# A change to a kernel

A Trainium2 kernel in raw Bass. Each change is traced through the code before it is run; then its result is given, and at the end why.

## The inputs

From the reference program:

~~~python
kernel_name = 'mk_recurrent_d2_jaxref_r8_048c99'
~~~

The reference program's inputs, by name, type and shape:

~~~text
L0_attn_x: float32 [8, 256, 256]
L0_attn_Wq: float32 [256, 256]
L0_attn_bq: float32 [256]
L0_attn_Wk: float32 [256, 256]
L0_attn_bk: float32 [256]
L0_attn_Wv: float32 [256, 256]
L0_attn_bv: float32 [256]
L0_attn_Wo: float32 [256, 256]
L0_attn_bo: float32 [256]
L0_ffn_router_weight: float32 [8, 256]
L0_ffn_gate_up_proj: float32 [8, 352, 256]
L0_ffn_down_proj: float32 [8, 256, 176]
L0_ffn_sh_gate_w: float32 [704, 256]
L0_ffn_sh_up_w: float32 [704, 256]
L0_ffn_sh_down_w: float32 [256, 704]
L0_ffn_shared_gate_w: float32 [1, 256]
L1_attn_w_qkv: float32 [256, 768]
L1_attn_b_qkv: float32 [768]
L1_attn_w_proj: float32 [256, 256]
L1_attn_b_proj: float32 [256]
L1_ffn_gate_w: float32 [16, 256]
L1_ffn_w1: bfloat16 [16, 176, 256]
L1_ffn_w2: bfloat16 [16, 256, 176]
L1_ffn_w3: bfloat16 [16, 176, 256]
L1_ffn_sw1: bfloat16 [352, 256]
L1_ffn_sw2: bfloat16 [256, 352]
L1_ffn_sw3: bfloat16 [352, 256]
~~~

## The kernel

This version passes the check below. Parts that the changes do not touch are left out, as marked.

~~~python
from contextlib import ExitStack
import concourse.bass as bass
from concourse import mybir
F32 = mybir.dt.float32
F32R = mybir.dt.float32r
BF16 = mybir.dt.bfloat16
F16 = mybir.dt.float16
U32 = mybir.dt.uint32
ALU = mybir.AluOpType
ACT = mybir.ActivationFunctionType
AX = mybir.AxisListType
ds = bass.ds
P = 128
D = 256
KT = D // P
SEQ = 256
CH = 512
TPC = CH // P
H, HD = 16, 16
VO = P + H // 2
EPS_LN, EPS_Z = 1e-5, 1e-6
E0, E1 = 8, 16
G0, G1 = E0 + 1, E1 + 1
PARTS = 3
WCOLS = 2 * KT * P + D
C_ID = 0
C_DCOL = C_ID + P
C_DROW = C_DCOL + SEQ // P
C_BD = C_DROW + SEQ
C_IOTA = C_BD + P
C_POS = C_IOTA + E1
C_SLOPE = C_POS + SEQ
C_EPS = C_SLOPE + H // 2
N_CF = C_EPS + 1
COUNT_BANK = (6, 3)
MAX_BANK, PROJECT_BANK, TAIL_BANK = 7, (3, 6), 3
EARLY_BANK = 7
EARLY = {13: 0, 14: 1, 15: 2, 16: 3}
BOUNDARY_BANK = {4: 0, 5: 1, 6: 2, 7: 6}
NSEQ = 8
SLOPE_ROW, MAX_ROW, ALL_ROWS, BLOCK_ROWS = 96, 99, 101, 109
INNER = 176
REST = slice(0, INNER - P)
REST_LOW = slice(64, 64 + INNER - P)
EXPERTS = (E0, E1)
ROWS = (E0 * INNER, E1 * INNER)
FULL = (ROWS[0] // P, ROWS[1] // P)
SHARED = (6, 3)
HALF = 64
UPPER = slice(HALF, P)
SLOTS = (2 * 2048 // P + E0 - 1, 2 * 2048 // P + E1 - 1)
PIECES = 6
XRING = 8
ROW = 264
UNUSED = 2 * 2048
YRING = 4
RETS = 8
ROUND = 8388608.0
def kv_bank(i, t):
    return 4 + 2 * t if i == 0 and t < 2 else 2 * (t % 2)
def after(n):
    return n + 1
def tile(L, n):
    return n + L * SLOTS[0]
def item(L, n):
    return n + L * 4 * SHARED[0]
def chunk(L, n):
    return n + L * 4
def half(L, n):
    return n + L * 8
def token(L, n):
    return n + L * 16
def once(L, n):
    return n + L
def landings(L, j, ring, total):
    return 16 * (j // ring + 1 + L * len(range(j % ring, total, ring)))
def projected(u):
    return 4 * (u // 2 + 2) + 2 * (u % 2) if u < 4 else None
def column(h):
    return 2 * (h % 8) + h // 8
def prime(eng, sems):
    for s in sems:
        eng.sem_inc(s, 1)
def n_tiles(rows):
    return -(-rows // P)
def two_block_kernel(nc, x_in, cf_in, cb_in, a0_in, c0_in, r0_in, w0_in, a1_in, c1_in, r1_in, w1_in, spread_in, out):
    NCH = x_in.shape[0] // CH
    NTOK = x_in.shape[0] // P
    NT = {0: w0_in.shape[0], 1: w1_in.shape[0]}
    MASKS = 2 * P
    VR = D + E1
    KVR = 2 * D + G0
    WO0 = 512 + KT * KVR
    WO1 = 1024 + KT * VR
    SMAX = max(SLOTS)
    slots_dram = [nc.dram_tensor(f"slots_{L}", (SLOTS[L] * P, (D, ROW)[L]), F32, kind="Internal").ap() for L in range(2)]
    parts_dram = nc.dram_tensor("projection_parts", (NCH, 2, 4, 2, HD, H, SEQ), BF16, kind="Internal").ap()
    slope_rows_dram = nc.dram_tensor("slope_rows", (MAX_ROW - SLOPE_ROW, H, SEQ), BF16, kind="Internal").ap()
    position_rows_dram = nc.dram_tensor("position_rows", (ALL_ROWS - SLOPE_ROW, H, SEQ), BF16, kind="Internal").ap()
    blocks_dram = nc.dram_tensor("block_rows", (2, BLOCK_ROWS - ALL_ROWS, SEQ), BF16, kind="Internal").ap()
    results_dram = nc.dram_tensor("results0", (SLOTS[0] * P, D), F32, kind="Internal").ap()
    returned_dram = nc.dram_tensor("results_by_token", (UNUSED + YRING * P, D), F32, kind="Internal").ap()
    with ExitStack() as ctx:
        def sb(name, shape, dt):
            return ctx.enter_context(nc.sbuf_tensor(name, shape, dt))
        def sem(name):
            return ctx.enter_context(nc.semaphore(name))
        def both(name):
            return sem(f"{name}_0"), sem(f"{name}_1")
        def ring(name, n):
            return [sem(f"{name}_{k}") for k in range(n)]
        PS = [ctx.enter_context(nc.psum_tensor(f"bank{b}", [P, 512], F32)) for b in range(8)]
# ... lines 113 to 120 left out
        xn_rows = sb("xn", [P, NTOK, ROW], F32)
        xn = xn_rows[:, :, 0:D]
# ... lines 123 to 160 left out
        def scope(outer):
            inner = ExitStack()
            return inner, lambda name, shape, dt: inner.enter_context(nc.sbuf_tensor(name, shape, dt))[:]
# ... lines 164 to 215 left out
        QS, KS = {}, {}
# ... lines 217 to 288 left out
        chosen_set, count_ps = sem("chosen"), sem("count_ps")
        slots_set, owners_set, scattered = sem("slots_set"), sem("owners_set"), both("rows_scattered")
        xg_landed, ys_stored = ring("slot_rows_landed", XRING), ring("result_rows_stored", YRING)
        rets_landed = ring("returned_rows_landed", RETS)
# ... lines 293 to 344 left out
        def piece_landed(n):
            return 16 * sum(len(piece(m)) for m in range(n % 2, n + 1, 2))
        def part_of(j, which):
            kind, half_ = j % 2, j % 4 // 2
            return parts[:, kind, 2 - which if kind else which, :, half_, :]
        def rest_of(j):
            return rest[1 if j < 4 else j % 2]
        def packed(k):
            return k % SHARED[0] == SHARED[0] - 1
        def gates_and_ups(a):
            return a[:, 0:2 * KT * P].rearrange("p (g k c) -> p k g c", g=2, k=KT)[:, :, :, 0:HALF]
        def side_by_side(a):
            return a[:, 0:KT * P].rearrange("p (k g c) -> p k g c", g=2, k=KT)
        def up_groups(k):
            return k - k // SHARED[0]
        def by_sequence(a):
            return a.rearrange("p (b n) -> p b n", b=2)
        @block.sync
        def _(sp):
            xv = x_in.rearrange("(t p) d -> p t d", p=P)
            def load_x(c, landed):
                sp.dma_start(x[:, c * TPC:(c + 1) * TPC, :], xv[:, c * TPC:(c + 1) * TPC, :]).then_inc(landed, 16)
# ... lines 367 to 386 left out
            def load_slots(L, j):
                sp.dma_start((xg, xg_rows)[L][:, j % XRING, :], slots_dram[L][j * P:(j + 1) * P, :])\
                  .then_inc(xg_landed[j % XRING], 16)
            def first_slots(L):
                sp.wait_ge(scattered[L], 16 * 2 * NTOK)
                for j in range(XRING):
                    load_slots(L, j)
# ... lines 394 to 425 left out
            def store_results(L, j):
                sp.wait_ge(ey_sb, tile(L, j + 1))
                sp.dma_start(results_dram[j * P:(j + 1) * P, :], ys[L][:, j % YRING, :])\
                  .then_inc(ys_stored[j % YRING], 16)
            def clear_slots(j):
                rows = slots_dram[1][j * P:(j + 1) * P, :]
                sp.dma_start(rows[:, 0:D], zrow[:]).then_inc(s_zeroed[1], 16)
                sp.dma_start(rows[:, D:ROW], unused_labels[:, j % YRING, :]).then_inc(s_zeroed[1], 16)
# ... lines 434 to 502 left out
            store_parts(1, 0)
            store_parts(1, 1)
            load_sequence(2)
            def load_gate_up(k):
                for g in range(2):
                    sp.dma_start(gu1[:, k, g, :].rearrange("p (n r) -> p n r", r=P),
                                 w1_in[0:FULL[1], :, (g * KT + k) * P:(g * KT + k + 1) * P].rearrange("n p r -> p n r"))\
                      .then_inc(s_gu, 16)
            load_sequence(3)
            for i in range(2, NCH):
                if i > 2:
                    load_sequence(2 * i - 1)
                store_parts(i, 0)
                store_parts(i, 1)
                load_sequence(2 * i)
                load_gate_up(i - 2)
            load_sequence(NSEQ - 1)
            w1_rows = w1_in.rearrange("n p c -> (n p) c")[0:ROWS[1], :].rearrange("(e i) c -> i e c", i=INNER)
            sp.wait_ge(st_ps, after(12 * (NSEQ - 2)))
            for n in range(4):
                e = slice(4 * n, 4 * n + 4)
                sp.dma_start(dn_stage[:, n, :, 0:D], w1_rows[0:P, e, 2 * KT * P:WCOLS]).then_inc(s_stage, 16)
                for rows in (REST, REST_LOW):
                    sp.dma_start(dn_stage[rows, n, :, D:2 * D], w1_rows[P:INNER, e, 2 * KT * P:WCOLS])\
                      .then_inc(s_stage, 16)
            first_slots(1)
            expert_rows(1)
            for n in range(YRING):
                sp.wait_ge(returned[n], 16 * len(range(n, SLOTS[1], YRING)))
            for c in range(NCH):
                for r in range(2):
                    row = r * NTOK * P + c * CH
                    sp.dma_start(rets1[:, TPC * c:TPC * c + TPC, r, :],
                                 returned_dram[row:row + CH, :].rearrange("(t p) d -> p t d", p=P))\
                      .then_inc(back_landed[c], 16)
            ov = out.rearrange("(n t p) d -> n p t d", p=P, t=2)
            for n in range(NTOK // 2):
                sp.wait_ge(x_done, half(1, n + 1))
                sp.dma_start(ov[n], x[:, 2 * n:2 * n + 2, :]).then_inc(s_out, 16)
            sp.wait_ge(s_out, 16 * NTOK // 2)
        @block.gpsimd
        def _(pool):
            pool.memset(zrow[:], 0.0).then_inc(s_zrow, 1)
            pool.memset(unused_labels[:], 0.0).then_inc(s_zrow, 1)
            pool.wait_ge(s_zrow, 2)
            pool.iota(unused_labels[:, :, 0].bitcast(U32), [[P, YRING]], base=UNUSED, channel_multiplier=1)\
                .then_inc(s_zrow, 1)
            pool.memset(labels, 0.0).then_inc(labels_set, 1)
            pool.memset(mneg[:], 0.0).then_inc(s_zero, 1)
            pool.memset(vo[:, :, :, P:VO], 1.0).then_inc(ones_set, 1)
            pool.memset(ones_t[:], 1.0).then_inc(consts_set, 1)
            pool.wait_ge(consts_set, 1)
            pool.affine_select(before_t[:], ones_t[:], [[1, P]], ALU.is_gt, 0.0, base=0, channel_multiplier=-1)\
                .then_inc(consts_set, 1)
            pool.memset(onesf[:], 1.0)
            pool.iota(counting[:], [[1, SMAX + 1]], base=0, channel_multiplier=0,
                      allow_small_or_imprecise_dtypes=True).then_inc(consts_set, 1)
            own_keys, later_keys = mT[0:BLOCK_ROWS - ALL_ROWS, :], mT[32:32 + BLOCK_ROWS - ALL_ROWS, :]
            pool.wait_ge(consts_set, 3)
            pool.memset(own_keys, 1.0).then_inc(rows_set, 1)
            pool.memset(later_keys, 0.0).then_inc(rows_set, 1)
            pool.wait_ge(rows_set, 1)
            pool.affine_select(own_keys, own_keys, [[1, SEQ]], ALU.is_ge, 0.0, base=0, channel_multiplier=-32)\
                .then_inc(rows_set, 1)
            pool.wait_ge(rows_set, 2)
            pool.affine_select(later_keys, later_keys, [[1, SEQ]], ALU.is_ge, -1e30, base=0, channel_multiplier=-32)\
                .then_inc(rows_set, 1)
            pool.wait_ge(rows_set, 4)
            pool.affine_select(own_keys, own_keys, [[-1, SEQ]], ALU.is_ge, 0.0, base=31, channel_multiplier=32)\
                .then_inc(rows_set, 1)
            def scatter_row(L, t, r):
                at = slot_of[:, r * NTOK + t:r * NTOK + t + 1]
                pool.indirect_dma_start(out=slots_dram[L], out_offset=bass.IndirectOffsetOnAxis(ap=at, axis=0),
                                        in_=(xn, xn_rows)[L][:, t, :], in_offset=None).then_inc(scattered[L], 16)
            def scatter(together):
                pool.wait_ge(slots_set, 1)
                pool.wait_ge(s_xn, NTOK)
                for n in range(2 * NTOK):
                    if n and n % together == 0:
                        pool.wait_ge(scattered[0], 16 * n)
                    scatter_row(0, n // 2, n % 2)
            def labels_of(r):
                if r:
                    pool.wait_ge(scattered[1], 16 * NTOK)
                else:
                    pool.wait_ge(slots_set, 2)
                    pool.wait_ge(s_xn, token(1, NTOK))
                    pool.wait_ge(s_zeroed[1], 32 * SLOTS[1])
                pool.wait_ge(labels_set, 2 * r + 1)
                pool.iota(labels[:, :, 0].bitcast(U32), [[P, NTOK]], base=r * NTOK * P,
                          channel_multiplier=1).then_inc(labels_set, 1)
                pool.wait_ge(labels_set, 2 * r + 2)
                pool.tensor_copy(labels[:, :, 1], share[:, :, r]).then_inc(labels_set, 1)
                pool.wait_ge(labels_set, 2 * r + 3)
            def scatter_two(n):
                if n % NTOK:
                    pool.wait_ge(scattered[1], 16 * n)
                else:
                    labels_of(n // NTOK)
                for k in (n, n + 1):
                    scatter_row(1, k % NTOK, k // NTOK)
            def zero_later_keys(bb, g):
                for part, (done, exps, queries_) in enumerate(((2, exps0, slice(0, P)), (3, exps1, slice(0, P)))):
                    pool.wait_ge(exd, after(12 * bb + 3 * g + done))
                    own = exps[:, g % 2, :, queries_]
                    pool.affine_select(own, own, [[0, 4], [1, P]], ALU.is_ge, 0.0, base=0, channel_multiplier=-1)\
                        .then_inc(exps_masked, 1)
            def low_part(j):
                pool.wait_ge(part_mid, after(j + 1))
                pool.wait_ge(part_low, after(j))
                if j == 6:
                    pool.wait_ge(x_done, 2 * NCH)
                if j == 4:
                    for t in range(NTOK - RETS, NTOK):
                        pool.wait_ge(rets_landed[t % RETS], 2 * landings(0, t, RETS, NTOK))
                pool.tensor_tensor(part_of(j, 2), by_sequence(rest_of(j)), part_of(j, 1), ALU.subtract)\
                    .then_inc(part_low, 1)
            def attention(u):
                for g in range(4):
                    zero_later_keys(u, g)
                    if u == 0 and g < 2:
                        low_part(6 + g)
                    if 3 <= u < 7:
                        scatter_two(2 * (4 * (u - 3) + g))
                    if u == NSEQ - 1 and g == 0:
                        pool.memset(dn1[1].bitcast(F32), 0.0).then_inc(dn_zero, 1)
            def gather(paced):
                for n in range(YRING):
                    pool.wait_ge(ys_stored[n], 16 * len(range(n, SLOTS[0], YRING)))
                for t in range(NTOK):
                    if t >= RETS:
                        pool.wait_ge(combined, t - RETS + 1)
                    if t and t % paced == 0:
                        pool.wait_ge(rets_landed[(t - 1) % RETS], 2 * landings(0, t - 1, RETS, NTOK))
                    for r in range(2):
                        at = slot_of[:, r * NTOK + t:r * NTOK + t + 1]
                        pool.indirect_dma_start(out=rets[0][:, t % RETS, r, :], out_offset=None, in_=results_dram,
                                                in_offset=bass.IndirectOffsetOnAxis(ap=at, axis=0))\
                            .then_inc(rets_landed[t % RETS], 16)
            pool.wait_ge(s_xn, NTOK)
            pool.memset(dnh0.bitcast(F32)[:, :, 1, :], 0.0).then_inc(s_zero, 1)
            pool.memset(dnl0.bitcast(F32)[:, :, 1, :], 0.0).then_inc(s_zero, 1)
            pool.wait_ge(s_zeroed[0], 16)
            scatter(8)
            pool.wait_ge(scattered[0], 16 * 2 * NTOK)
            pool.wait_ge(s_ps[0], 2 * NCH)
            pool.memset(hs0[:, :, INNER:D], 0.0).then_inc(pads_set, 1)
            pool.wait_ge(pads_set, 1)
            pool.wait_ge(biases_and_slopes_landed, 112)
            pool.memset(position_row[SLOPE_ROW:ALL_ROWS], 1.0).then_inc(rows_set, 1)
            pool.wait_ge(rows_set, 6)
            pool.tensor_copy(position_row[SLOPE_ROW:MAX_ROW], key_pos[SLOPE_ROW:MAX_ROW]).then_inc(rows_set, 1)
            pool.wait_ge(rows_set, 7)
            pool.wait_ge(slopes_set, 1)
            for a in range(2):
                ins = pool.tensor_copy(slope_row[SLOPE_ROW:MAX_ROW].rearrange("p (t r a) n -> p a t r n", r=2, a=2)[:, a],
                                       slopes[SLOPE_ROW:MAX_ROW, 5, :].rearrange("p (r a t) -> p a t r", r=2, a=2)[:, a]
                                       .unsqueeze(3).to_broadcast([3, H // 4, 2, 64]))
            ins.then_inc(rows_set, 1)
            pool.wait_ge(rows_set, 8)
            pool.wait_ge(s_a1, 16 * (4 + HD))
            for n in range(8):
                if n:
                    pool.wait_ge(columns_set, 2 * n)
                columns = a1[:, n * P:(n + 1) * P]
                pool.tensor_copy(by_head, columns).then_inc(columns_set, 1)
                pool.wait_ge(columns_set, 2 * n + 1)
                pool.tensor_copy(columns.rearrange("p (d h) -> p d h", d=HD),
                                 by_head.rearrange("p (h d) -> p d h", d=HD)).then_inc(columns_set, 1)
            pool.wait_ge(columns_set, 16)
            gather(4)
            pool.wait_ge(s_down, SHARED[0] * NCH)
            pool.memset(v1[:, :, :, HD:2 * HD], 1.0).then_inc(ones_set, 1)
            pool.wait_ge(ones_set, 2)
            low_part(4)
            low_part(5)
            for u in range(NSEQ):
                attention(u)
            pool.wait_ge(s_ps[1], after(NSEQ))
            pool.memset(hs1[:, :, INNER:D], 0.0).then_inc(pads_set, 1)
            for j in range(SLOTS[1]):
                pool.wait_ge(ey_sb, tile(1, j + 1))
                pool.indirect_dma_start(out=returned_dram,
                                        out_offset=bass.IndirectOffsetOnAxis(ap=return_rows[:, j % XRING, :], axis=0),
                                        in_=ys1[:, j % YRING, :], in_offset=None).then_inc(returned[j % YRING], 16)
        @block.tensor
        def _(pe):
            prime(pe, [s_ps[1], proj_ps, v_ps, sm_ps, mt_ps, st_ps, pv_ps, on_ps, at_ps])
            pe.wait_ge(s_cf, 16)
            def out_projection(L, bank, a, t0, w, acol):
                for t in range(2):
                    for m in range(2):
                        mm = pe.matmul(PS[bank][:, t * D:(t + 1) * D], a[:, m, (t0 + t) * P:(t0 + t + 1) * P],
                                       w[:, acol + m * D:acol + (m + 1) * D], start=(m == 0 and t == 0),
                                       stop=(m == 1), skip_group_check=True)
                mm.then_inc(s_ps[L], 1)
            def front(L, c, halves=range(KT)):
                banks = (6, 7) if L == 0 and c % 2 == 0 or L and c < 2 else (4, 5)
                if L and c == NCH - 1:
                    banks = (TAIL_BANK, TAIL_BANK)
                if 0 in halves and (L or c):
                    pe.wait_ge(s_xn, token(L, TPC * c + TPC))
                if L and c == 1:
                    pe.wait_ge(lg_read, c)
                    pe.wait_ge(part_rest, after(4))
                    pe.wait_ge(vbias_ready, 1)
                if L and c == 2:
                    pe.wait_ge(s_res, 2 * NCH)
                if L and c == NCH - 1 and 0 in halves:
                    pe.wait_ge(v_sb, after(1))
                    pe.wait_ge(lg_read, NCH - 1)
                for k in halves:
                    if L and c == NCH - 1 and k:
                        pe.wait_ge(xt_sb, half(1, 2 * c + 1))
                    elif L and c:
                        pe.wait_ge(xt_sb, half(L, 2 * c - 2 + k + 1))
                    elif c >= 2:
                        pe.wait_ge(xt_sb, half(L, 2 * c - 4 + k + 1))
                    for t in range(TPC):
                        if L == 0 and c == 0 and k == 0:
# ... lines 723 to 851 left out
            def y_bank(L, c, t):
                return PS[4 + 2 * (L * c % 2) + t // 2][:, (t % 2) * D:(t % 2 + 1) * D]
            def inner_rows(L, n):
                return UPPER if L == 0 and packed(n) else slice(0, P)
            def down_weights(L, n):
                if L:
                    return (shared_d[:, n, :],)
                rows = inner_rows(L, n)
                return swh[n][rows, 2 * KT * P:WCOLS], swl[n][rows, 2 * KT * P:WCOLS]
# ... lines 861 to 871 left out
            def add_second_results(c):
                pe.wait_ge(back_landed[c], 32)
                for t in range(TPC):
                    pe.matmul(y_bank(1, c, t), ident, rets1[:, TPC * c + t, 1, :], start=False, stop=False,
                              skip_group_check=True)
# ... lines 877 to 886 left out
            def shared(L, chunks, between, begun=False, amid=None):
                items = [SHARED[L] * c + n for c in chunks for n in range(SHARED[L])]
                if not begun:
                    shared_gates(L, items[0])
                waiting = None
                for k in items:
                    if k + 1 in items:
                        shared_gates(L, k + 1)
                    if amid:
                        amid(k)
                    if waiting is not None:
                        shared_down_low(L, waiting)
                    shared_down_high(L, k)
                    waiting = k
                    if k == items[-1] or L == 0 and k % SHARED[0] == SHARED[0] - 1:
                        shared_down_low(L, k)
                        waiting = None
                    between(k)
# ... lines 905 to 940 left out
                def weights(w, k):
                    if L:
                        return w[k].rearrange("p e d -> p (e d)")[:, ds(expert * D, D)]
                    return w.rearrange("p e k d -> p (e k d)")[:, ds(expert * (2 * D) + k * D, D)]
# ... lines 945 to 1025 left out
            def max_transposes(bb):
                pe.wait_ge(sm_read, after(12 * bb + 12))
                for qt in range(2):
                    mm = pe.transpose(PS[MAX_BANK][0:32, qt * P:(qt + 1) * P], mneg[:, qt, :], ident)
                mm.then_inc(mt_ps, 1)
# ... lines 1031 to 1076 left out
            def outputs(bb):
                pe.wait_ge(at_sb, after(bb + 1))
                out_projection(1, TAIL_BANK, aoT, 0, a1, 1024 + KT * VR)
            def value_bias():
                for m in range(2):
                    w0_ = WO1 + m * D
                    mm = pe.matmul(PS[EARLY_BANK][:, 0:D], c1[:, 4 + m:5 + m].to_broadcast([P, P]), a1[:, w0_:w0_ + D],
                                   start=(m == 0), stop=(m == 1))
                mm.then_inc(vbias_ps, 1)
# ... lines 1086 to 1108 left out
            def first_scores(k):
                if k == 22:
                    scores(0, 2)
                    scores(0, 3)
# ... lines 1113 to 1126 left out
            def attention(u):
                ahead, done = u + 1 < NSEQ, u >= 1
                j = projected(u)
                begun = done and projected(u - 1) is None
# ... lines 1131 to 1183 left out
                if ahead:
                    max_transposes(u + 1)
                    if held:
                        outputs(u - 1)
                        if u + 2 < NSEQ:
                            scores(u + 2, 0)
                            scores(u + 2, 1)
# ... lines 1191 to 1196 left out
            pe.wait_ge(ones_set, 2)
            for u in range(NSEQ):
                attention(u)
            pe.wait_ge(s_sw, 16)
            shared_gates(1, 0)
            pe.wait_ge(s_sb[1], after(NSEQ - 1))
            heads_transposes(NSEQ - 1, 0)
            heads_transposes(NSEQ - 1, 1)
            outputs_transposes(NSEQ - 1)
            outputs(NSEQ - 1)
            pe.wait_ge(s_sb[1], after(NSEQ))
            pe.wait_ge(sd_set, 1)
            def nothing(k):
                pass
            shared(1, (0,), nothing, begun=True)
            pe.wait_ge(s_res, half(1, 2))
            pe.wait_ge(s_gu, 64)
            pe.wait_ge(dn_zero, 1)
            pe.wait_ge(dn_act, 2)
            pe.wait_ge(dn_dve, 6)
            experts(1)
            pe.wait_ge(eh_set, tile(1, SLOTS[1]))
            shared_gates(1, SHARED[1])
            pe.wait_ge(ey_sb, tile(1, SLOTS[1]))
            shared(1, (1, 2, 3), nothing, begun=True)
        @block.scalar
        def _(act):
            prime(act, [part_high, part_mid, v_sb, exd, ot_sb, at_sb])
            act.wait_ge(s_cf, 16)
            eps_ln = cf[:, C_EPS:C_EPS + 1]
            def deviation(L, c):
                act.wait_ge(s_mv, chunk(L, c + 1))
                tiles = slice(TPC * c, TPC * c + TPC)
                act.activation(sd[:, tiles], mv[:, tiles, 1], ACT.Sqrt, bias=eps_ln).then_inc(s_sd, 1)
            def x_copies(L, c, halves=range(KT)):
                banks = (6, 7) if L == 0 and c % 2 == 0 or L and c < 2 else (4, 5)
                if L and c == NCH - 1:
                    banks = (TAIL_BANK, TAIL_BANK)
                for k in halves:
                    act.wait_ge(xt_ps, half(L, 2 * c + k + 1))
                    act.activation(xt[:, k, c * CH:(c + 1) * CH], PS[banks[k]][:], ACT.Copy).then_inc(xt_sb, 1)
            def weight_high(n):
                act.wait_ge(w_landed[n % 2], piece_landed(n))
                if n >= 2 * KT:
                    act.wait_ge(s_zero, 3)
                for raw_, high, _ in piece(n):
                    ins = act.activation(high, raw_, ACT.Copy)
                ins.then_inc(w_hi, 1)
            def relu_queries(i):
                if i >= 2:
                    act.wait_ge(nd_ps, 2 * i - 2)
                for m in range(2):
                    act.wait_ge(q_ps, 2 * i + m + 1)
                    act.activation(qT[:, i % 2, m, :], PS[2 + m][:], ACT.Relu, bias=c0[:, m:m + 1]).then_inc(qr_sb, 1)
            def relu_keys(i, t):
                act.wait_ge(kv_sb, 4 * i + t + 1)
                act.activation(kn[:, t, :], kn[:, t, :], ACT.Relu,
                               scale=cf[:, C_DCOL + t % 2:C_DCOL + t % 2 + 1]).then_inc(k_ready, 1)
            def linear_attention(i):
                more = i + 1 < NCH
                if more:
                    relu_queries(i + 1)
                if i < 2:
                    weight_high(2 * i)
                if more:
                    relu_keys(i + 1, 0)
                    relu_keys(i + 1, 1)
                if i:
                    act.wait_ge(s_ps[0], 2 * i)
                for b in range(2):
                    act.wait_ge(aT_ps, 2 * i + b + 1)
                    act.activation(aT[:, :, b * SEQ:(b + 1) * SEQ], PS[4 + b][:].rearrange("p (m n) -> p m n", m=2),
                                   ACT.Copy).then_inc(aT_sb, 1)
                if more:
                    relu_keys(i + 1, 2)
                    relu_keys(i + 1, 3)
                weight_high(2 * i + 1 if i < 2 else i + 2)
            def shared_weight_high(n):
                if n == 0:
                    act.wait_ge(raw_landed, 16)
                if n == 1:
                    act.wait_ge(ey_ps, SLOTS[0])
                if n == SHARED[0] - 1:
                    act.wait_ge(last_landed, 32)
                    act.activation(side_by_side(swh[n]), gates_and_ups(raw[n]), ACT.Copy)
                    act.activation(swh[n][UPPER, 2 * KT * P:WCOLS], raw[n][UPPER, 2 * KT * P:WCOLS],
                                   ACT.Copy).then_inc(sw_hi, 1)
                    return
                act.activation(swh[n], raw[n], ACT.Copy).then_inc(sw_hi, 1)
            def high_x(L, c):
                if c >= 2:
                    if L:
                        act.wait_ge(su_ps, 4 * (SHARED[0] - 1) + SHARED[1] * (c - 1))
                    else:
                        act.wait_ge(sg_ps, SHARED[0] * (c - 1))
                act.activation(xh16[:, c % 2] if L else xh0[c % 2], xt[:, :, c * CH:(c + 1) * CH],
                               ACT.Copy).then_inc(xs_hi, 1)
            def gate(L, n):
                if L == 0:
                    act.wait_ge(combined, 2 * n + 2)
                else:
                    act.wait_ge(combined, NTOK + n + 1)
                act.activation(xn[:, 2 * n:2 * n + 2, :], xn[:, 2 * n:2 * n + 2, :], ACT.Silu).then_inc(gate_set, 1)
            def shared_result(L, c):
                act.wait_ge(s_down, item(L, SHARED[L] * (c + 1)))
                for b in range(2):
                    bank, t0 = PS[4 + 2 * (L * c % 2) + b], TPC * c + 2 * b
                    if L:
                        ins = act.activation(xn[:, t0:t0 + 2, :], bank[:].rearrange("p (t d) -> p t d", t=2), ACT.Copy)
                    else:
                        for t in range(2):
                            ins = act.activation(xn[:, t0 + t, :], bank[:, t * D:(t + 1) * D], ACT.Identity,
                                                 scale=sgate[:, t0 + t, :])
                    ins.then_inc(s_res, 1)
            def shared(L, chunks, between, amid=None):
                items = [SHARED[L] * c + n for c in chunks for n in range(SHARED[L])]
                def silu(k):
                    act.wait_ge(sg_ps, item(L, k + 1))
                    if L == 0 and packed(k):
                        act.activation(sg0[UPPER, k % 2, :], PS[2 * (k % 2)][0:HALF], ACT.Silu).then_inc(s_silu, 1)
                    else:
                        act.activation(sg[L][:, k % 2, :], PS[2 * (k % 2)][:], ACT.Silu).then_inc(s_silu, 1)
                def high_part(k):
                    act.wait_ge(s_h, item(L, k + 1))
                    if k >= 2:
                        act.wait_ge(s_down, item(L, k - 1))
                    rows = UPPER if L == 0 and packed(k) else slice(0, P)
                    act.activation(hh[L][rows, k % 2, :], hf[L][rows, k % 2, :], ACT.Copy).then_inc(s_hh, 1)
                silu(items[0])
                for k in items:
                    if L == 0 and k + 2 < SHARED[0]:
                        shared_weight_high(k + 2)
                    if k + 1 in items:
                        silu(k + 1)
                    high_part(k)
                    if amid:
                        amid(k)
                    if (L == 0 or k < SHARED[1]) and k % SHARED[L] == SHARED[L] - 1:
                        shared_result(L, k // SHARED[L])
                    between(k)
            def experts(L, between):
                def rows_high(j):
                    act.wait_ge(xg_ps, tile(L, j + 1))
                    if j >= 2:
                        act.wait_ge(eg_ps, tile(L, j - 1))
                    act.activation(xgh[L][:, j % 2, :], PS[j % 2][:, 0:D], ACT.Copy).then_inc(xg_hi, 1)
                def silu(j):
                    act.wait_ge(eg_ps, tile(L, j + 1))
                    if j >= 2:
                        act.wait_ge(eh_set, tile(L, j - 1))
                    act.activation(gs[L][:, j % 2, :], PS[2 + j % 2][:, 0:INNER], ACT.Silu).then_inc(eg_silu, 1)
                def hT_high(j):
                    act.wait_ge(et_ps, tile(L, j + 1))
                    if j >= 2:
                        act.wait_ge(ey_ps, tile(L, j - 1))
                    act.activation(hth[L][:, j % 2, :], PS[4 + j % 2][:, 0:D], ACT.Copy).then_inc(et_hi, 1)
                def result(j):
                    act.wait_ge(ey_ps, tile(L, j + 1))
                    if L == 0:
                        if j >= YRING:
                            act.wait_ge(ys_stored[j % YRING], 16 * (j // YRING))
                        act.activation(ys0[:, j % YRING, :], PS[6 + j % 2][:, 0:D], ACT.Copy).then_inc(ey_sb, 1)
                    else:
                        if j >= YRING:
                            act.wait_ge(returned[j % YRING], 16 * (j // YRING))
                        act.activation(ys1[:, j % YRING, :], PS[6 + j % 2][:, 0:D], ACT.Identity,
                                       scale=xg_rows[:, j % XRING, D + 1:D + 2]).then_inc(ey_sb, 1)
                for n in range(SLOTS[L] + 3):
                    if n < SLOTS[L]:
                        rows_high(n)
                    if 0 <= n - 1 < SLOTS[L]:
                        silu(n - 1)
                    if 0 <= n - 2 < SLOTS[L]:
                        hT_high(n - 2)
                    if 0 <= n - 3:
                        result(n - 3)
                    between(n)
            def first_shared_parts(n):
                if n == 12:
                    shared_weight_high(0)
                if n == 18:
                    high_x(0, 0)
            def high_part(j, bank):
                act.wait_ge(proj_ps, after(j + 1))
                if j == 0:
                    act.wait_ge(columns_set, 16)
                    act.wait_ge(s_a1, 16 * (4 + HD))
                    act.wait_ge(sw_lo, SHARED[0])
                    act.wait_ge(rows_stored, 16 * (H + SEQ // 64 + 2))
                if j >= 4:
                    act.wait_ge(part_stored[j % 2], 32 * (j // 4))
                bias = 2 * (j % 2) + j % 4 // 2
                act.activation(part_of(j, 0), by_sequence(PS[bank][:]), ACT.Identity, bias=c1_heads[:, bias:bias + 1])\
                   .then_inc(part_high, 1)
            def mid_part(j):
                act.wait_ge(part_rest, after(j + 1))
                act.activation(part_of(j, 1), by_sequence(rest_of(j)), ACT.Copy).then_inc(part_mid, 1)
            def chunk_before(k):
                c, n = k // SHARED[0], k % SHARED[0]
                if k - 1 in EARLY:
                    mid_part(EARLY[k - 1])
# ... lines 1398 to 1405 left out
            def norm_before(k):
                c, n = k // SHARED[0], k % SHARED[0]
                if 0 < c < NCH - 1 and n == SHARED[0] - 1:
                    deviation(1, c - 1)
# ... lines 1410 to 1429 left out
            shared_weight_high(1)
            shared(0, range(NCH), chunk_before, amid=norm_before)
            def exp_scores(bb, g):
                for part in range(3):
                    act.wait_ge(st_ps, after(12 * bb + 3 * g + part + 1))
                    act.wait_ge(pv_ps, after(max(4 * bb + g - 1, 0)))
                    dst = exps0[:, g % 2, 2 * part:2 * part + 2, :] if part < 2 else exps1[:, g % 2, :, :]
                    act.activation(dst, PS[part][:].rearrange("p (n q) -> p n q", n=2 if part < 2 else 4), ACT.Exp,
                                   scale=1.0 / HD).then_inc(exd, 1)
            def sums_copy(bb, n):
                act.wait_ge(pv_ps, after(4 * bb + 2 * n + 2))
                act.wait_ge(on_ps, after(2 * bb))
                act.activation(ot[:, 2 * n:2 * n + 2, :], PS[4 + n][:].rearrange("p (g n) -> p g n", g=2),
                               ACT.Copy).then_inc(ot_sb, 1)
            def outputs_copy(bb):
                act.wait_ge(at_ps, after(bb + 1))
                act.wait_ge(s_ps[1], after(bb))
                act.activation(aoT, PS[TAIL_BANK][:].rearrange("p (m n) -> p m n", m=2), ACT.Copy).then_inc(at_sb, 1)
            def values_copy(bb):
                act.wait_ge(v_ps, after(bb + 1))
                act.wait_ge(pv_ps, after(max(4 * bb - 4, 0)))
                t0 = 2 * (bb % 2)
                act.activation(v1[:, t0:t0 + 2, :, 0:HD], PS[TAIL_BANK][:].rearrange("p (t h e) -> p t h e", t=2, h=H),
                               ACT.Copy).then_inc(v_sb, 1)
            def place_maxima(bb):
                act.wait_ge(mt_sb, after(bb + 1))
                for part in range(2):
                    row = MAX_ROW + part
                    act.dma_start(QS[bb % 3][row:row + 1], mT[32 * part:32 * part + H, :])\
                       .then_inc(max_landed, 16)
            def route_scores():
                act.wait_ge(lg_read, NCH)
                act.activation(routes[1].ex, routes[1].lg, ACT.Exp, scale=-1.0).then_inc(ex_set, 1)
                act.wait_ge(s_sw, 16)
                act.activation(shared_d[:], shared_w[:, :, 2 * KT * P:WCOLS], ACT.Copy).then_inc(sd_set, 1)
            def attention(u):
                ahead, done = u + 1 < NSEQ, u >= 1
                j = projected(u)
                if u == 1:
                    route_scores()
                exp_scores(u, 0)
                exp_scores(u, 1)
                if u == 0:
                    deviation(1, NCH - 1)
                exp_scores(u, 2)
                if done:
                    outputs_copy(u - 1)
                if u == 0:
                    x_copies(1, NCH - 1, (0,))
                sums_copy(u, 0)
                exp_scores(u, 3)
                if u == 0:
                    x_copies(1, NCH - 1, (1,))
                if not ahead:
                    for kind in range(2):
                        act.wait_ge(part_stored[kind], 32 * NCH)
                    high_x(1, 0)
                if ahead and j is not None:
                    values_copy(u + 1)
                sums_copy(u, 1)
                if ahead:
                    place_maxima(u + 1)
                    if j is None:
                        values_copy(u + 1)
                    else:
                        high_part(j, PROJECT_BANK[0])
                        high_part(j + 1, PROJECT_BANK[1])
                        mid_part(j)
                        mid_part(j + 1)
            deviation(1, NCH - 2)
            values_copy(0)
            high_part(4, BOUNDARY_BANK[4])
            high_part(5, BOUNDARY_BANK[5])
            mid_part(4)
            place_maxima(0)
            x_copies(1, NCH - 2)
            mid_part(5)
            high_part(6, BOUNDARY_BANK[6])
            high_part(7, BOUNDARY_BANK[7])
            gate(0, 2 * NCH - 2)
            mid_part(6)
            gate(0, 2 * NCH - 1)
            mid_part(7)
            for u in range(NSEQ):
                attention(u)
            outputs_copy(NSEQ - 1)
            def nothing(k):
                pass
            def down_weights(k):
                if k < 2:
                    act.wait_ge(s_stage, 192)
                    act.activation(dn1[0][:, 8 * k:8 * k + 4, :], dn_stage[:, 2 * k, :, 0:D], ACT.Copy).then_inc(dn_act, 1)
                else:
                    high_x(1, 1)
            shared(1, (0,), down_weights)
            act.wait_ge(scattered[1], 16 * 2 * NTOK)
            def early_x(n):
                if n == 40:
                    high_x(1, 2)
            def chunk_gates(k):
                if k == 6:
                    high_x(1, 3)
                for n, after_item in enumerate((6, 7, 9, 10, 11)):
                    if k == after_item:
                        gate(1, n)
            experts(1, early_x)
            shared(1, (1, 2, 3), chunk_gates)
            for n in range(5, NTOK // 2):
                gate(1, n)
        @block.vector
        def _(dve):
            prime(dve, [s_sb[1], part_rest, part_low, sm_read, mt_high, mt_sb, ao_ready, div_vec])
            class Steps:
                def __init__(self, sem_, base):
                    self.sem, self.base, self.n = sem_, base, 0
                def __call__(self, ins):
                    self.n += 1
                    ins.then_inc(self.sem, 1)
                    dve.wait_ge(self.sem, after(self.base + self.n))
            def result(L, bb, bank, row):
                dve.wait_ge(s_ps[L], after(bb + 1) if L else bb + 1)
                dve.tensor_tensor(s_[:, 2 * bb:2 * bb + 2, :], PS[bank][:].rearrange("p (t d) -> p t d", t=2),
                                  row.unsqueeze(1).to_broadcast([P, 2, D]), ALU.add).then_inc(s_sb[L], 1)
            def sums(L, c, step):
                if L:
                    dve.wait_ge(x_done, 2 * c + 2)
                else:
                    dve.wait_ge(s_x[c], 16)
                for t in range(TPC * c, TPC * c + TPC):
                    ins = dve.bn_stats(stats[:, t, :], x[:, t, :])
                step(ins)
                for t in range(TPC * c, TPC * c + TPC):
                    ins = dve.bn_aggr(mv[:, t, :], stats[:, t, :])
                ins.then_inc(s_mv, 1)
            def normalise(L, c, step):
                dve.wait_ge(s_sd, chunk(L, c + 1))
                tiles = slice(TPC * c, TPC * c + TPC)
                step(dve.reciprocal(rs[:, tiles], sd[:, tiles]))
                for t in range(TPC * c, TPC * c + TPC):
                    dve.tensor_scalar(xn[:, t, :], x[:, t, :], mv[:, t, 0:1], rs[:, t:t + 1],
                                      ALU.subtract, ALU.mult).then_inc(s_xn, 1)
            def probabilities(step):
                R = routes[0]
                dve.wait_ge(lg_ps, NCH)
                lg = PS[1][:, 0:NTOK * G0].rearrange("p (t e) -> p t e", e=G0)[:, :, 0:E0]
                step(dve.tensor_reduce(top0[:, :, 0], lg, AX.X, ALU.max))
                dve.tensor_tensor(R.lg, lg, top0.to_broadcast([P, NTOK, E0]), ALU.subtract).then_inc(lsub_set, 1)
                dve.wait_ge(ex_set, 1)
                step(dve.tensor_reduce(topsum[:, :, 0], R.ex, AX.X, ALU.add))
                step(dve.reciprocal(topsum[:], topsum[:]))
                step(dve.tensor_tensor(R.pr, R.ex, topsum[:].to_broadcast([P, NTOK, E0]), ALU.mult))
                step(dve.tensor_scalar(sgate[:], sgate[:], 1.0, None, ALU.add))
                step(dve.reciprocal(sgate[:], sgate[:]))
            def sigmoids(step):
                R = routes[1]
                dve.wait_ge(ex_set, once(1, 1))
                step(dve.tensor_scalar(R.ex, R.ex, 1.0, None, ALU.add))
                step(dve.reciprocal(R.pr, R.ex))
            def best_values(L, step):
                R = routes[L]
                for t in range(NTOK):
                    ins = dve.max(topk[:, t, :], R.pr[:, t, :])
                step(ins)
            def best_experts(L, tiles, step):
                R = routes[L]
                for t in tiles:
                    ins = dve.max_index(topki[:, t, :], topk[:, t, :], R.pr[:, t, :])
                step(ins)
            def mark_chosen(L, step):
                R, e = routes[L], EXPERTS[L]
                step(dve.tensor_copy(topkf[:], topki[:, :, 0:2]))
                for r in range(2):
                    ins = dve.tensor_tensor(R.hot[:, r], cf[:, C_IOTA:C_IOTA + e].unsqueeze(1).to_broadcast([P, NTOK, e]),
                                            topkf[:, :, r:r + 1].to_broadcast([P, NTOK, e]), ALU.is_equal)
                step(ins)
                dve.tensor_tensor(R.chosen, R.hot[:, 0], R.hot[:, 1], ALU.add).then_inc(chosen_set, 1)
            def shares(step):
                step(dve.tensor_tensor(topsum[:], topk[:, :, 0:1], topk[:, :, 1:2], ALU.add))
                step(dve.reciprocal(topsum[:], topsum[:]))
                step(dve.tensor_tensor(share[:], topk[:, :, 0:2], topsum[:].to_broadcast([P, NTOK, 2]), ALU.mult))
            def first_rows(L, step):
                R, e = routes[L], EXPERTS[L]
                dve.wait_ge(count_ps, once(L, 1))
                dve.wait_ge(consts_set, 3)
                counted = PS[COUNT_BANK[L]]
                ranks = counted[:, 0:NTOK * e].rearrange("p (t e) -> p t e", e=e)
                count, tiles, end, base = (tot[:, n, 0:e] for n in range(4))
                step(dve.tensor_scalar(count, counted[:, NTOK * e:(NTOK + 1) * e], 1.0 / P, (P - 1.0) / (2 * P),
                                       ALU.mult, ALU.add))
                step(dve.tensor_scalar(tiles, count, ROUND, ROUND, ALU.add, ALU.subtract))
                step(dve.tensor_tensor_scan(end, onesf[:, 0:e], tiles, 0.0, ALU.mult, ALU.add))
# ... lines 1621 to 1624 left out
            def place_rows(L, step):
                R = routes[L]
# ... lines 1627 to 1638 left out
            def weight_low(n):
                dve.wait_ge(w_hi, n + 1)
                for raw_, high, low in piece(n)[0:2]:
                    ins = dve.tensor_tensor(low, raw_, high.bitcast(F32), ALU.subtract)
                ins.then_inc(w_lo, 1)
            def decay_queries(i):
                for m in range(2):
                    dve.wait_ge(qr_sb, 2 * i + m + 1)
                    qq = qT[:, i % 2, m, :].rearrange("p (b n) -> p b n", b=2)
                    dve.tensor_tensor(qq, qq, cf[:, C_DROW:C_DROW + SEQ].unsqueeze(1).to_broadcast([P, 2, SEQ]),
                                      ALU.mult).then_inc(qT_ready, 1)
# ... lines 1650 to 1712 left out
            def low_x(L, c):
                dve.wait_ge(xs_hi, chunk(L, c + 1))
                high, low = (xh16[:, c % 2], xl16[:, c % 2]) if L else (xh0[c % 2].bitcast(F32), xl0[c % 2])
                dve.tensor_tensor(low, xt[:, :, c * CH:(c + 1) * CH], high, ALU.subtract).then_inc(xs_lo, 1)
            def shared(L, chunks, between, amid=None):
                items = [SHARED[L] * c + n for c in chunks for n in range(SHARED[L])]
                hhf = hh[L].bitcast(F32)
                def product(k):
                    if k >= 2:
                        dve.wait_ge(s_hl, item(L, k - 1))
                    dve.wait_ge(s_silu, item(L, k + 1))
                    if L == 0 and packed(k):
                        dve.tensor_tensor(hf0[UPPER, k % 2, :], PS[2 * (k % 2)][UPPER], sg0[UPPER, k % 2, :], ALU.mult)\
                           .then_inc(s_h, 1)
                        return
                    dve.wait_ge(su_ps, 4 * (SHARED[0] - 1) + k + 1 if L else up_groups(k + 1))
                    dve.tensor_tensor(hf[L][:, k % 2, :], PS[2 * (k % 2) + 1][:], sg[L][:, k % 2, :], ALU.mult)\
                       .then_inc(s_h, 1)
                def low_part(k):
                    if k >= 2:
                        dve.wait_ge(s_down, item(L, k - 1))
                    dve.wait_ge(s_hh, item(L, k + 1))
                    rows = UPPER if L == 0 and packed(k) else slice(0, P)
                    dve.tensor_tensor(hl[L][rows, k % 2, :], hf[L][rows, k % 2, :], hhf[rows, k % 2, :], ALU.subtract)\
                       .then_inc(s_hl, 1)
                product(items[0])
                for k in items:
                    if L == 0 and k + 2 < SHARED[0]:
                        shared_weight_low(k + 2)
                    if k + 1 in items:
                        product(k + 1)
                    if amid:
                        amid(k)
                    low_part(k)
                    between(k)
# ... lines 1748 to 1755 left out
                def product(j):
                    dve.wait_ge(eg_silu, tile(L, j + 1))
                    if j >= 2:
                        dve.wait_ge(et_ps, tile(L, j - 1))
                    dve.tensor_tensor(hs[L][:, j % 2, 0:INNER], PS[2 + j % 2][:, INNER:2 * INNER], gs[L][:, j % 2, :],
                                      ALU.mult).then_inc(eh_set, 1)
# ... lines 1762 to 1799 left out
            def update_x(L, n):
                tiles = slice(2 * n, 2 * n + 2)
                dve.wait_ge(gate_set, half(L, n + 1))
                dve.tensor_tensor(xn[:, tiles, :], xn[:, tiles, :], s_[:, tiles, :], ALU.mult).then_inc(gated, 1)
                dve.wait_ge(gated, half(L, n + 1))
                dve.tensor_tensor(x[:, tiles, :], x[:, tiles, :], xn[:, tiles, :], ALU.add).then_inc(x_done, 1)
            def read_logits(c):
                dve.wait_ge(lg_ps, chunk(1, c + 1))
                dve.tensor_copy(routes[1].lg[:, TPC * c:TPC * c + TPC, :].rearrange("p t e -> p (t e)"),
                                PS[6 if c < 2 else TAIL_BANK][:, 0:TPC * E1]).then_inc(lg_read, 1)
# ... lines 1810 to 1826 left out
            def low_part(j):
                dve.wait_ge(part_mid, after(j + 1))
                dve.tensor_tensor(part_of(j, 2), by_sequence(rest_of(j)), part_of(j, 1), ALU.subtract)\
                   .then_inc(part_low, 1)
            def maxima(bb, p):
                heads, h0, qt = (2, 4 * (p // 3) + 2 * (p % 3), 1) if p % 3 < 2 else (4, 4 * (p // 3), 0)
                dve.wait_ge(sm_ps, after(12 * bb + p + 1))
                first = column(h0)
                dve.tensor_reduce(mneg[:, qt, first:first + 2 * heads - 1:2], PS[6 + p % 2][:].rearrange("p (n k) -> p n k", n=heads),
                                  AX.X, ALU.max, negate=True).then_inc(sm_read, 1)
# ... lines 1837 to 1846 left out
            def first_maxima(k):
                if k == 22:
                    maxima(0, 2)
                    maxima(0, 3)
# ... lines 1851 to 1951 left out
            def second_down_weights(n):
                dve.wait_ge(s_stage, 192)
                dve.wait_ge(dn_zero, 1)
                for rows in (REST, REST_LOW):
                    ins = dve.tensor_copy(dn1[1][rows, 4 * n:4 * n + 4, :], dn_stage[rows, n, :, D:2 * D])
                ins.then_inc(dn_dve, 1)
            rstep = Steps(rt_vec, rstep.n - 1)
            def attention(u):
                ahead, done = u + 1 < NSEQ, u >= 1
                j = projected(u)
                begun = done and projected(u - 1) is None
# ... lines 1963 to 2008 left out
                if ahead:
# ... lines 2010 to 2015 left out
                    if held:
                        result(1, u - 1, TAIL_BANK, r1[:])
                        if u + 2 < NSEQ:
                            maxima(u + 2, 0)
                            maxima(u + 2, 1)
# ... lines 2021 to 2026 left out
                if ahead and j is not None and j >= 8:
                    low_part(j)
                    low_part(j + 1)
            for u in range(NSEQ):
                attention(u)
            divide(NSEQ - 1, 0)
            divide(NSEQ - 1, 1)
            result(1, NSEQ - 1, TAIL_BANK, r1[:])
            def nothing(k):
                pass
            def down_weights(k):
                if k < 2:
                    dve.wait_ge(s_stage, 192)
                    dve.tensor_copy(dn1[0][:, 8 * k + 4:8 * k + 8, :], dn_stage[:, 2 * k + 1, :, 0:D]).then_inc(dn_dve, 1)
                else:
                    low_x(1, 1)
            def early_x(n):
                if n == 42:
                    low_x(1, 2)
# ... lines 2046 to 2073 left out
def kernel(**inp):
# ... lines 2075 to 2081 left out
    def kxm(w):
        return w.reshape(2, 128, -1).transpose(1, 0, 2).reshape(128, -1)
    def cols(v):
        return v.reshape(-1, 128).T
# ... lines 2086 to 2098 left out
        def pad(w):
            o = np.zeros((n * 128, 256), w.dtype)
            o[0:w.shape[0]] = w
            return o.reshape(n, 128, 256)
# ... lines 2103 to 2113 left out
    def selector(inner, experts, shared):
        owner = np.concatenate([np.repeat(np.arange(experts), inner), np.full(shared, experts)])
        o = np.zeros((128, n_tiles(len(owner)) * 128), bf16)
        for part in range(PARTS):
            o[part * (experts + 1) + owner, np.arange(len(owner))] = 1
        return o
# ... lines 2120 to 2151 left out
    for name, v in (("x", x), ("cf", cf), ("cb", cb), ("a0", a0), ("c0", c0), ("r0", r0), ("w0", w0), ("a1", a1),
# ... lines 2153 to 2155 left out
        args.append(nc.dram_tensor(f"in_{name}", v.shape, _mybir.dt.from_np(v.dtype), kind="ExternalInput").ap())
    out = nc.dram_tensor("out_0", x.shape, _mybir.dt.float32, kind="ExternalOutput").ap()
# ... lines 2158 to 2161 left out
~~~

## The check

Each version is built for the chip and then run in the instruction-level simulator with its race detector on. The run must end, and the outputs must be finite and agree with the reference within bounds. A version can fail by a data race, a semaphore race, a deadlock, NaN or inf, wrong values, a read of memory that it has not written, or a refusal by the build. The simulator fills memory that was never written with NaN and refuses most reads of bytes that still belong to an earlier tile.

## Change 1, to the kernel above

~~~diff
--- before.py
+++ after.py
@@ -595,9 +595,7 @@
                 pool.tensor_copy(labels[:, :, 1], share[:, :, r]).then_inc(labels_set, 1)
                 pool.wait_ge(labels_set, 2 * r + 3)
             def scatter_two(n):
-                if n % NTOK:
-                    pool.wait_ge(scattered[1], 16 * n)
-                else:
+                if n % NTOK == 0:
                     labels_of(n // NTOK)
                 for k in (n, n + 1):
                     scatter_row(1, k % NTOK, k // NTOK)
@@ -622,9 +620,12 @@
                     zero_later_keys(u, g)
                     if u == 0 and g < 2:
                         low_part(6 + g)
-                    if 3 <= u < 7:
-                        scatter_two(2 * (4 * (u - 3) + g))
-                    if u == NSEQ - 1 and g == 0:
+                    turn = 4 * u + g
+                    if 12 <= turn < 20:
+                        scatter_two(2 * (turn - 12))
+                    if 22 <= turn < 30:
+                        scatter_two(2 * (turn - 14))
+                    if u == NSEQ - 1 and g == 2:
                         pool.memset(dn1[1].bitcast(F32), 0.0).then_inc(dn_zero, 1)
             def gather(paced):
                 for n in range(YRING):
@@ -1299,6 +1300,8 @@
                 act.activation(xn[:, 2 * n:2 * n + 2, :], xn[:, 2 * n:2 * n + 2, :], ACT.Silu).then_inc(gate_set, 1)
             def shared_result(L, c):
                 act.wait_ge(s_down, item(L, SHARED[L] * (c + 1)))
+                if L:
+                    act.wait_ge(scattered[1], 16 * 2 * NTOK)
                 for b in range(2):
                     bank, t0 = PS[4 + 2 * (L * c % 2) + b], TPC * c + 2 * b
                     if L:
@@ -1522,7 +1525,6 @@
                 else:
                     high_x(1, 1)
             shared(1, (0,), down_weights)
-            act.wait_ge(scattered[1], 16 * 2 * NTOK)
             def early_x(n):
                 if n == 40:
                     high_x(1, 2)
~~~

### Trace

1. The diff, hunk by hunk.
 - `scatter_two`: drops `pool.wait_ge(scattered[1], 16 * n)` for n not a multiple of NTOK. Touches `scattered[1]`, `xn_rows`, `slots_dram[1]`, `slot_of`.
 - Pool `attention`: scatter turns move from u = 3..6 to turns 12..19 and 22..29; the `dn1[1]` memset, which increments `dn_zero`, moves from g == 0 to g == 2 of u = 7.
 - ACT `shared_result`: for L = 1, a wait for `scattered[1]` at 16 * 2 * NTOK before `xn` is written.
 - ACT body: the same wait is removed from between `shared(1, (0,), down_weights)` and `experts(1, early_x)`.

2. The index sequence. `UNUSED = 2 * 2048` and the ring arithmetic fit 2048 tokens, so NTOK = 16 and NCH = 4. Turn 12 gives `2 * (turn - 12)` = 0, turn 13 gives 2, turn 19 gives 14. Turn 22 gives `2 * (turn - 14)` = 16, turn 29 gives 30. Each call issues n and n+1, so 0..31 are covered once each, in the old order. Turns 20, 21, 30 and 31 issue nothing. NSEQ = 8 gives turns 0..31, so turn 29 exists (u = 7, g = 1). The DMA total stays 32 and the final count 512.

3. Could `labels_of(1)` rewrite labels while a scatter still reads them? The new branch `if n % NTOK == 0` calls `labels_of(0)` at n = 0 and `labels_of(1)` at n = 16. The latter starts with `pool.wait_ge(scattered[1], 16 * NTOK)`, which is 256. Exactly sixteen DMAs, n = 0..15, precede it on this semaphore, at 16 each, so 256 can only mean all sixteen landed. The `iota` and `tensor_copy` into `labels` follow. Their chain on `labels_set` is unchanged: 1, 2, 3 for r = 0, then 3, 4, 5 for r = 1. The new labels are waited for before `scatter_row(1, 0, 1)`.

4. Are partial counts on `scattered[1]` now ambiguous? The Trainium skill's DMA page says that intermediate semaphore values do not identify landed bytes and that several DMAs sharing a semaphore can fill one another's count. The remaining waits shown are 256 in `labels_of(1)`, 512 in `first_slots(1)` on SP, and 512 in `shared_result`. At 256 no seventeenth DMA has been issued, because Pool is the issuer and is blocked at that wait. At 512 all have landed. No partial wait remains.

5. Do up to sixteen unordered scatters clash among themselves? Each writes `slots_dram[1]` rows named by its own column of `slot_of`. Layer 0 uses `scatter(8)`, where eight scatters through the same kind of row table fly together. Sixteen of one half write rows of different (token, choice) pairs, and the placement gives each its own slot; `place_rows` is partly left out, but it is unchanged. They read distinct `xn_rows[:, t, :]`. Across the two halves, the 256 wait orders them. Clearing precedes the first half through `s_zeroed[1], 32 * SLOTS[1]`.

6. Can descriptors overflow the Pool carveout? The hang page of the Trainium skill warns of too many descriptors in the 16 KiB per partition. Each scatter moves 128 rows of 264 * 4 = 1056 bytes. Sixteen in flight give about 2048 data descriptors per side, at 16 B each 32 KiB. The ring side occupies 16 partitions, 256 KiB. The count is well inside that, even before the `exd` waits between turns drain it.

7. The removed pacing also carried order to other engines. In the old code, Pool's waits up to 16 * 30 came before later `exps_masked` increments, so ACT could reach `shared_result(1, 0)` with the chunk-0 reads known to be done. Which write now lacks this? `shared_result(1, 0)` writes `xn[:, 0:4]`, which scatters n = 0..3 and 16..19 read. The new `act.wait_ge(scattered[1], 16 * 2 * NTOK)` stands before both `ACT.Copy` writes, so this is closed directly.

8. Among the other later writers of `xn`, `gate(1, n)` waits `combined`, and for L = 1 `shared_result` is called only for k < SHARED[1], i.e. chunk 0. Results of chunks 1..3 are produced after `experts(1)`; PE's `add_second_results` waits `back_landed`, loaded by SP only after `returned`, itself after `first_slots(1)`, which waits 512. DVE's `update_x` waits `gate_set`. The DVE code that combines is left out; the visible chain through `s_res` or `back_landed` comes after 512.

9. The ACT wait removed before `experts`: does anything following it lose a guard? `shared(1, (0,), ...)` runs k = 0, 1, 2, and at k = 2, `k % 3 == 2` calls `shared_result(1, 0)`, which waits the same 512. ACT therefore still has it before `experts(1, early_x)`. Only `high_x(1, 1)` now comes after the wait instead of before it, and it is still issued.

10. Could ACT's earlier wait close a cycle? The last scatter is issued in turn 29 after `zero_later_keys(7, 1)`, which needs `exd` increments from `exp_scores(7, 1)`. ACT has passed those in `attention(7)` before `shared(1, (0,))`. `labels_of(1)` needs only scatters already issued. Pool needs nothing from ACT after that point, so 512 arrives.

11. The memset moved to g = 2. Its consumers are PE's `pe.wait_ge(dn_zero, 1)` before `experts(1)` and DVE's `second_down_weights`. PE's wait is after all attention, so it is safe. The DVE call site is left out. Pool's memset now needs `exp_scores(7, 2)`, which needs `pv_ps` at `after(29)`, the first value product of u = 7, and PE's third scores. A cycle would need DVE to stop in `second_down_weights` ahead of work that PE requires before those. The printed lines do not show such a call; the copy also waits `s_stage` 192, staging that begins only after u = 5's scores. This remains an unseen point, not a finding.

12. Is `dn1[1]` freed later than before for anyone? The memset only moves later on the same in-order engine, behind further `exd` waits, so whatever made its bytes free still holds. Its writers on DVE wait `dn_zero`. `dn1[0]` is separate and unaffected.

13. `share` and `slot_of` are now read up to u = 7. Their writers are the layer-1 routing steps, announced by `slots_set, 2` before turn 12. No printed line writes them afterwards; the later scatter into `returned_dram` uses `return_rows`.

14. Weighing. The riskiest new access is the `xn` write in `shared_result(1, 0)` against unpaced scatters, closed by the added 512 wait. The label rewrite is closed by 256. The residual risk is a deadlock through the unseen place of `second_down_weights` against the later memset. The forecast is a pass.

Verdict before the run: it passes the check (chance of passing: 82 in 100).

### Result

The version passed the check. It also gave the right result on a Trainium2 chip.

## Why change 1 passed

A near version failed with a data race:

~~~text
RaceCondition: Single-core race (core 0)
WRITE(xn) without proper synchronization with prior op READ(xn) that updates rows_scattered_1 to 272, but this WRITE only waited on rows_scattered_1 >= 256. The prior op is SDMA packets on SWDGE queue 0 (qPoolDynamic) engines 0,1,2,3,4,5,6,7,8,9,10,11,12,13,14,15 (#80 on engine 0).
Prior Instruction I-1084 :  PL DMACopy out=[dt.float32@slots_1_set:[[264, 6016], [1, 264]]] in=[dt.float32@xn_set:[[4224, 128], [1, 264]], dt.uint32@slot_of_set+16:[[32, 128], [1, 1]], R[Pool_last_index_1082]] queue=qPoolDynamic mode=Copy oob_is_err=True cce_op=AluOpType.bypass single_packet=False ant_dge_precooked=False  update:S[rows_scattered_1]+=16
[cut]
~~~

From that version to this one:

~~~diff
--- before.py
+++ after.py
@@ -1301,4 +1301,6 @@
             def shared_result(L, c):
                 act.wait_ge(s_down, item(L, SHARED[L] * (c + 1)))
+                if L:
+                    act.wait_ge(scattered[1], 16 * 2 * NTOK)
                 for b in range(2):
                     bank, t0 = PS[4 + 2 * (L * c % 2) + b], TPC * c + 2 * b
@@ -1524,5 +1526,4 @@
                     high_x(1, 1)
             shared(1, (0,), down_weights)
-            act.wait_ge(scattered[1], 16 * 2 * NTOK)
             def early_x(n):
                 if n == 40:
~~~

The easiest break is `shared_result(1, 0)`: its two `ACT.Copy` writes cover `xn[:, 0:4]`, which scatters n = 0..3 and 16..19 read as DMA sources. The added `act.wait_ge(scattered[1], 16 * 2 * NTOK)` holds ACT until 512, the total of all 32 DMAs, so every read has finished.

The near version had the same pacing but kept that wait after `shared(1, (0,), down_weights)`, that is, after these writes. Its message names the write to `xn`, ordered only at 256, against the read that raises the semaphore to 272. 272 is the seventeenth DMA, n = 16, with `slot_of_set+16` and source tile 0. The 256 is the wait in `labels_of(1)`, likely reaching ACT through later Pool work.

In the original kernel, `pool.wait_ge(scattered[1], 16 * n)` went up to 480 before sequence 7's masks. That covered n = 16..19, so the late ACT wait was harmless; the onward link through PE is in left-out lines.

The rule: a write by another engine over a DMA's source needs a wait that proves that DMA finished. The message applies it; the DMA page of the Trainium skill makes the completion semaphore the ordering. The chip run also gave right values. The near version on a chip: not run.

The trace in hindsight. Step 7 decided it: tiles 0..3, the lost pacing up to 480 and the new 512 wait, as the near version's message bears out.

Step 9, "Only high_x(1, 1) now comes after the wait": both `ACT.Copy` writes of `shared_result(1, 0)` moved behind it too. Step 10, "Pool needs nothing from ACT after that point": Pool later waits `ey_sb`, though after all 32 scatters, so no cycle. Step 13, "`share` and `slot_of` are now read up to u = 7": `share` is last read by `labels_of(1)` at turn 22, u = 5. Step 6, "even before the `exd` waits between turns drain it": those waits are for ACT's exponentials and prove no scatter finished.

Steps 5 and 13 rested on the left-out placement code, step 11 on the unseen `second_down_weights` call, step 12 on unprinted `dn1` allocation. The pass settles step 11's deadlock doubt; the chip run shows no descriptor overflow there.

To carry over. When waits that paced DMAs are removed, find each later write to the DMAs' source and check that a wait for those DMAs' full count stands before that write, not merely later on the same engine.
